# A change to a kernel

A Trainium2 kernel in raw Bass. Each change is traced through the code before it is run; then its result is given, and at the end why.

## The inputs

From the reference program:

~~~python
kernel_name = 'mk_vit_tower_cls_d1_tok_img256_r4_722f26'
~~~

The reference program's inputs, by name, type and shape:

~~~text
x: float32 [4, 64, 128, 64]
cls_tok: float32 [1, 1, 64]
L0_tok_W: float32 [64, 1152]
L0_attn_Wq: float32 [64, 64]
L0_attn_bq: float32 [64]
L0_attn_Wk: float32 [64, 64]
L0_attn_bk: float32 [64]
L0_attn_Wv: float32 [64, 64]
L0_attn_bv: float32 [64]
L0_attn_beta: float32 [2]
L0_ffn_Wg: float32 [64, 8]
L0_ffn_bg: float32 [8]
L0_ffn_W1: float32 [8, 64, 256]
L0_ffn_b1: float32 [8, 256]
L0_ffn_W2: float32 [8, 256, 64]
L0_ffn_b2: float32 [8, 64]
~~~

## The kernel

This version passes the check below. Parts that the changes do not touch are left out, as marked.

~~~python
from contextlib import ExitStack
import numpy as np
import concourse.bass as bass
from concourse import mybir
F32 = mybir.dt.float32
F16 = mybir.dt.float16
ALU = mybir.AluOpType
ACT = mybir.ActivationFunctionType
AX_X = mybir.AxisListType.X
B, C, T, V = 4, 64, 128, 64
PATCH, STRIDE = 16, 8
NP = T // STRIDE
NBLK = NP + 1
NF = 2 * (PATCH // 2 + 1)
D = 64
SEQ = V * NP
TILES = SEQ // 128
# ... lines 18 to 32 left out
def build(nc, x, cls_tok, wf, wqk, wv, beta, wg, bg, w1, b1, w2, b2,
          dft, ident, qtab, ktab, negmask, before, sel, out):
    ctx = ExitStack()
    with ctx:
        def sb(name, shape, dt=F32):
            return ctx.enter_context(nc.sbuf_tensor(name, shape, dt))
        def sem(name):
            return ctx.enter_context(nc.semaphore(name))
        xs = sb("xs", [128, B * XB])
        def later(first, n):
            assert first + n <= B * XB
            return xs[:, first:first + n]
        AD, AE = ALL * D, ALL * E * E
        P32 = later(4 * SEQ, 2 * SEQ).rearrange("p (r n) -> p r n", r=2)
        Phi, Plo = (later(2 * SEQ * k, 2 * SEQ).bitcast(F16).rearrange("p (r n) -> p r n", r=4) for k in range(2))
        hid_first = later(0, 4 * SEQ).rearrange("p (r n) -> p r n", r=4)
        wspread = later(4 * SEQ, 2 * SEQ).rearrange("p (r n) -> p r n", r=2)
        own = 6 * SEQ
        diff = later(own + AD, AE).rearrange("p (t e f) -> p t e f", e=E, f=E)
        equal = later(own + AD + AE, AE).rearrange("p (t e f) -> p t e f", e=E, f=E)
        wcur = later(own + AD + 2 * AE, AD // 2).bitcast(F16).rearrange("p (t g e) -> p t g e", g=2, e=32)
# ... lines 54 to 60 stand in the diff
        dft_sb = sb("dft_sb", [OG * NF, OG * PATCH])
        G = sb("G", [128, 4, 2, 64])
        parts = sb("parts", [128, SEQ])
        FH = parts[:, :].bitcast(F16)
        fold = sb("fold", [128, D])
        fold16 = sb("fold16", [128, D], F16)
        wp_sb = sb("wp_sb", [128, 3 * D])
        WPh = sb("WPh", [128, 3 * D], F16)
        WPl = sb("WPl", [128, 3 * D], F16)
        bp_sb = sb("bp_sb", [128, 3 * D])
        bias16 = sb("bias16", [128, 3 * D], F16)
        ones16 = sb("ones16", [128, 512], F16)
        h_tok = sb("h_tok", [128, B * TILES + 1, D])
        centred = sb("centred", [128, TILES + 1, D])
        squares = sb("squares", [128, TILES + 1, D])
        n32 = sb("n32", [128, TILES + 1, D])
        nt16 = sb("nt16", [128, TILES + 1, 2 * D], F16)
        stats = sb("stats", [128, 5, TILES + 1])
# ... lines 79 to 136 left out
        ps = ctx.enter_context(nc.psum_tensor("ps", [128, 8, 512], F32))
        def banks(first, count=1):
            return ps[:, first:first + count, :].rearrange("p b n -> p (b n)")
# ... lines 140 to 166 left out
        tok_done = sem("tok_done")
        tok_copied = sem("tok_copied")
        n1_squared = sem("n1_squared")
        n1_sumsq = sem("n1_sumsq")
        n1_var = sem("n1_var")
        n1_rstd = sem("n1_rstd")
        n1_scaled = sem("n1_scaled")
        n1_hi = sem("n1_hi")
        n1_lo = sem("n1_lo")
        cls_hi = sem("cls_hi")
        cls_lo = sem("cls_lo")
        proj_w_hi = sem("proj_w_hi")
# ... lines 179 to 185 stand in the diff
        ln_sumsq = sem("ln_sumsq")
        ln_var = sem("ln_var")
        ln_rstd = sem("ln_rstd")
        ln_done = sem("ln_done")
        norm_T = sem("norm_T")
        xT_copied = sem("xT_copied")
        qk_done = sem("qk_done")
# ... lines 193 to 199 stand in the diff
        k_hi = sem("k_hi")
        k_lo = sem("k_lo")
        v_done = sem("v_done")
        v_lo = sem("v_lo")
        side_full = [sem("side_full0"), sem("side_full1")]
        side_free = [sem("side_free0"), sem("side_free1")]
        m_ready = sem("m_ready")
        mcls_max = sem("mcls_max")
        first_full = sem("first_full")
        first_free = sem("first_free")
        mcls_ready = sem("mcls_ready")
        score_done = sem("score_done")
# ... lines 212 to 324 left out
                engine.dma_start(to[:, FIRST:NP, :], src[:, FIRST:NP, :]).then_inc(x_landed[b], 16)
            else:
                engine.dma_start(to[:, 0:NP, :], src).then_inc(x_landed[b], 16)
        def blocks_of(b):
            return xs[:, b * XB:(b + 1) * XB].rearrange("p (j q v) -> p j q v", q=4, v=V)
        def last_step(b):
            return blocks_of(b)[64:128, NP - 1, 3:4, :].broadcast_to([64, 4, V])
        def norm_banks(k):
            return banks(6 if k == B else 4, 2)
        def value_bank(b):
            return {B - 2: 2, B - 1: 6}.get(b, 4)
        def row_of(b, k):
# ... lines 337 to 344 stand in the diff
            return 2 * (t % 4) + t // 4
        def first_pair(i):
            return 2 if i in (1, 3, 6) else 6
        block = ctx.enter_context(nc.Block())
        @block.sync
        def _(sp):
            sp.dma_start(wf_sb[:, :, :], wf.rearrange("p (r n) -> p r n", n=128)).then_inc(emb_w_landed, 16)
            load_half(sp, 0, 0)
            for g in range(2):
                sp.dma_start(wp_sb[64 * g:64 * g + 64, 0:2 * D], wqk[0:D, :]).then_inc(proj_w_landed, 16)
                sp.dma_start(wp_sb[64 * g:64 * g + 64, 2 * D:3 * D], wv[0:D, :]).then_inc(proj_w_landed, 16)
            sp.wait_ge(bias_cleared, 1)
# ... lines 357 to 385 left out
            with sp.Fori(0, B - 1) as b:
                sp.wait_ge(tokens_done, b + 1)
                sp.dma_start(out[bass.ds(b, 1), 1:SEQ + 1, :].rearrange("a (i p) d -> p (a i) d", p=128),
                             h_tok[:, bass.ds(b * TILES, TILES), :]).then_inc(stored, 16)
            for k in range(2):
                sp.wait_ge(tokens_done, B + k)
                sp.dma_start(out[B - 1, 1 + 512 * k:513 + 512 * k, :].rearrange("(i p) d -> p i d", p=128),
                             h_tok[:, (B - 1) * TILES + 4 * k:(B - 1) * TILES + 4 * k + 4, :]).then_inc(stored, 16)
            sp.wait_ge(stored, 16 * (B + 2))
        @block.scalar
        def _(act):
# ... lines 397 to 400 left out
            act.dma_start(h_tok[0:CROWS, B * TILES, :], cls_tok[0].broadcast_to([CROWS, D])).then_inc(cls_landed, 16)
            act.dma_start(qtab_sb[96:128, :], qtab).then_inc(aug_landed, 16)
            act.dma_start(qcol[96:128, 0:1], beta).then_inc(aug_landed, 16)
            act.dma_start(qcol[96:128, 1:2], negmask).then_inc(aug_landed, 16)
            load_half(act, 1, 1)
            act.wait_ge(emb_w_summed, 1)
            for o, m, summed in G_PARTS:
                nc.scalar.activation(G[64:128, :, :, o:o + m], summed(1), ACT.Copy).then_inc(emb_w_ready, 1)
            def square(k, rows, tiles):
                act.wait_ge(ln_centred, k + 1)
                nc.scalar.activation(squares[0:rows, 0:tiles, :], centred[0:rows, 0:tiles, :], ACT.Square, scale=D ** -0.5).then_inc(ln_squared, 1)
            def copy_parts(b):
                act.wait_ge(emb_done, b + 1)
# ... lines 414 to 427 stand in the diff
            def take_transposed(k, n):
                act.wait_ge(norm_T, k + 1)
                nc.scalar.activation(xT[:, 0:n], norm_banks(k)[:, 0:n], ACT.Copy).then_inc(xT_copied, 1)
            def project_queries_hi(k, cols, n):
                act.wait_ge(qk_done, k + 1)
                nc.scalar.activation(QB[0:64, cols], banks(6, 2)[0:64, 0:n], ACT.Copy, scale=QSCALE / WSCALE).then_inc(q_hi, 1)
            def project_keys_hi(k, cols, n):
                act.wait_ge(qk_done, k + 1)
                nc.scalar.activation(KB[64:128, cols], banks(6, 2)[64:128, 0:n], ACT.Copy, scale=1 / WSCALE).then_inc(k_hi, 1)
            def project_hi(k, cols, n):
                project_queries_hi(k, cols, n)
                project_keys_hi(k, cols, n)
            def last_columns(h):
                return slice((B - 1) * SEQ + 512 * h, (B - 1) * SEQ + 512 * h + 512)
            def project_last_hi(h):
                act.wait_ge(qk_done, B + 1 + h)
                nc.scalar.activation(QB[0:64, last_columns(h)], ps[0:64, 6 + h, :], ACT.Copy, scale=QSCALE / WSCALE).then_inc(q_hi, 1)
                nc.scalar.activation(KB[64:128, last_columns(h)], ps[64:128, 6 + h, :], ACT.Copy, scale=1 / WSCALE).then_inc(k_hi, 1)
            def project_hi_again(k, cols):
                act.wait_ge(q_hi, k + 1)
                nc.scalar.activation(QA[0:64, cols], QB[0:64, cols], ACT.Copy).then_inc(hi_again, 1)
                act.wait_ge(k_hi, k + 1)
                nc.scalar.activation(KA[0:64, cols], KB[64:128, cols], ACT.Copy).then_inc(hi_again, 1)
            def values_hi(b):
                act.wait_ge(v_done, b + 2)
                nc.scalar.activation(Vh[:, b * TILES:(b + 1) * TILES, 0:D], ps[:, value_bank(b), :].rearrange("p (t d) -> p t d", d=D),
                                     ACT.Copy, scale=1 / WSCALE).then_inc(v_hi, 1)
# ... lines 455 to 459 left out
            nc.scalar.activation(WPh[:, :], wp_sb[:, :], ACT.Copy, scale=WSCALE).then_inc(proj_w_hi, 1)
            nc.scalar.activation(bias16[:, :], bp_sb[:, :], ACT.Copy, scale=WSCALE).then_inc(proj_w_hi, 1)
# ... lines 462 to 465 left out
            nc.scalar.activation(Vc[:, 0:D], ps[0:CROWS, 4, 0:D], ACT.Copy, scale=1 / WSCALE).then_inc(v_hi, 1)
            copy_parts(0)
            load_half(act, 3, 1)
            square_first(0)
            take_tokens(0)
            split_high(0)
            def split_weights():
                act.wait_ge(ffn_w_landed, 96)
                nc.scalar.activation(WA[:, :], w1f[:, 0:E * H], ACT.Copy, scale=WSCALE).then_inc(w1_hi, 1)
                act.wait_ge(gate_w_landed, 64)
                nc.scalar.activation(GA[:, :], wgf[:, :], ACT.Copy, scale=WSCALE).then_inc(w1_hi, 1)
                act.wait_ge(b2_landed, 64)
                nc.scalar.activation(B2A[:, :, :], b2f[:, :, :], ACT.Copy).then_inc(b2_hi, 1)
            for b in range(1, B - 1):
# ... lines 480 to 483 left out
                square_first(b)
# ... lines 485 to 490 left out
            def row_of_maxima(b):
                for k in range(2):
                    act.wait_ge(side_full[k], side(b, "row", k))
                    row, bank = row_of(b, k)
                    nc.scalar.activation(QA[64:65, b * SEQ + 512 * k:b * SEQ + 512 * k + 512], ps[row:row + 1, bank, :],
                                         ACT.Copy).then_inc(side_free[k], 1)
# ... lines 497 to 499 left out
            def exponentials(b):
                for t in range(TILES):
                    act.wait_ge(score_done, b * TILES + t + 1)
                    act.wait_ge(hi_used, b * TILES + t + 1)
                    nc.scalar.activation(Phi[:, t % PART_RING, :], banks(2 * (t % 2), 2), ACT.Exp).then_inc(phi_done, 1)
                    if b == 0 and t == 0:
                        project_keys_hi(B - 1, batch_cols(B - 2), SEQ)
                    elif b == 0 and t == TILES - 2:
                        split_high(B - 1)
                    elif b == B - 1 and t == 3:
                        square(N2, 128, TILES)
                    elif b == B - 1 and t == TILES - 2:
                        class_exponentials()
                    elif b == B - 1 and t == TILES - 1:
                        take_norm(0)
                    if b * TILES + t >= P_RING:
                        act.wait_ge(*low_of(*divmod(b * TILES + t - P_RING, TILES)))
                    nc.scalar.activation(P32[:, t % P_RING, :], banks(2 * (t % 2), 2), ACT.Exp).then_inc(exp_done, 1)
# ... lines 518 to 524 stand in the diff
                        project_last_hi(0)
                        project_last_hi(1)
                    if t == TILES - 2 and b < B - 1:
                        row_of_maxima(b + 1)
                        class_key(b + 1)
                    if b == B - 2 and t == TILES - 1:
                        values_hi(B - 1)
            def class_exponentials():
                act.wait_ge(consts_set, 5)
                act.wait_ge(cq_scored, 1)
                nc.scalar.activation(Pz32[:, :], ps[:, 6, 0:B * TILES], ACT.Exp).then_inc(cq_exp, 1)
                nc.scalar.activation(diagonal(Pzh), ps[:, 6, 0:B * TILES].rearrange("p (b t) -> p b t", b=B), ACT.Exp).then_inc(cq_exp, 1)
                nc.scalar.activation(Pzc[:, :], ps[0:1, 6, B * TILES:B * TILES + B], ACT.Exp).then_inc(cq_exp, 1)
            def take_norm(c):
                act.wait_ge(n2_T, c + 1)
                nc.scalar.activation(FA[:, tokens_of(c)], banks(6, 2)[:, 0:128 * tile_count(c)], ACT.Copy).then_inc(f_hi, 1)
            def take_weights(c):
                act.wait_ge(w1_lo, 4)
                act.wait_ge(wT_done, c + 1)
                nc.scalar.activation(weights_of(c), ps[:, 6, :] if c < B else ps[0:64, 6, 0:B], ACT.Copy).then_inc(wT_copied, 1)
# ... lines 545 to 547 left out
            def copy_spread(b, p):
# ... lines 549 to 551 left out
                nc.scalar.activation(wspread[:, p % 2, :], banks(6, 2), ACT.Copy).then_inc(spread_copied, 1)
# ... lines 553 to 558 left out
            def gelu(b, x):
# ... lines 560 to 564 left out
                nc.scalar.activation(hid(x), banks(2 * (x % 2), 2), ACT.Gelu,
                                     bias=b1_sb[:, n:n + 1], scale=1.0 / WSCALE).then_inc(gelu_done, 1)
# ... lines 567 to 602 left out
            act.wait_ge(ocls_step, 4)
            act.dma_start(out[:, 0, :], h_tok[0:B, B * TILES, :]).then_inc(stored, 16)
        @block.vector
        def _(dve):
            nc.vector.memset(h_tok[:, B * TILES, :], 0.0).then_inc(clstok_cleared, 1)
            nc.vector.memset(b2f[:, :, :], 0.0).then_inc(b2_cleared, 1)
            nc.vector.memset(QA[64:96, :], 0.0).then_inc(ones_set, 1)
            nc.vector.memset(Vh[:, :, D:D + 1], 1.0).then_inc(ones_set, 1)
            nc.vector.memset(Vl[:, :, D:D + 1], 0.0).then_inc(ones_set, 1)
            nc.vector.memset(Vc[:, D:D + 1], 1.0).then_inc(ones_set, 1)
            dve.wait_ge(ident_landed, 16)
            nc.vector.tensor_copy(ident16[:, :], ic[:, 0:128]).then_inc(ident16_set, 1)
            nc.vector.tensor_tensor(fold[:, :], ic[:, 0:D], ic[:, D:2 * D], ALU.add).then_inc(ident16_set, 1)
# ... lines 616 to 624 stand in the diff
            def pad(b):
                dve.wait_ge(x_landed[b], 32)
                for h in range(2):
                    nc.vector.tensor_copy(blocks_of(b)[64 * h:64 * h + 64, NP, :, :], last_step(b)).then_inc(padded, 1)
            def spread(a, shape):
                return a.unsqueeze(2).broadcast_to(shape)
            def norm_centre(k, src, rows, tiles):
                r, s = slice(0, rows), slice(0, tiles)
                nc.vector.tensor_reduce(stats[r, 0, s], src, AX_X, ALU.add).then_inc(ln_sum, 1)
                dve.wait_ge(ln_sum, k + 1)
                nc.vector.scalar_tensor_tensor(centred[r, s, :], spread(stats[r, 0, s], [rows, tiles, D]), -1.0 / D, src,
                                               ALU.mult, ALU.add).then_inc(ln_centred, 1)
            def norm_variance(k, rows, tiles):
                r, s = slice(0, rows), slice(0, tiles)
                dve.wait_ge(ln_squared, k + 1)
                nc.vector.tensor_reduce(stats[r, 2, s], squares[r, s, :], AX_X, ALU.add).then_inc(ln_sumsq, 1)
            def norm_scale(k, rows, tiles, to):
                r, s = slice(0, rows), slice(0, tiles)
                dve.wait_ge(ln_rstd, k + 1)
                nc.vector.tensor_tensor(to, centred[r, s, :], spread(stats[r, 4, s], [rows, tiles, D]), ALU.mult).then_inc(ln_done, 1)
            dve.wait_ge(cls_landed, 16)
            norm_centre(0, h_tok[0:CROWS, B * TILES:ALL, :], CROWS, 1)
            norm_variance(0, CROWS, 1)
            norm_scale(0, CROWS, 1, n32[0:CROWS, 0:1, :])
            dve.wait_ge(ln_done, 1)
            nc.vector.tensor_copy(nt16[0:CROWS, 0, 0:D], n32[0:CROWS, 0, :]).then_inc(cls_hi, 1)
            dve.wait_ge(cls_hi, 1)
            nc.vector.tensor_tensor(nt16[0:CROWS, 0, D:2 * D], n32[0:CROWS, 0, :], nt16[0:CROWS, 0, 0:D], ALU.subtract).then_inc(cls_lo, 1)
            pad(0)
            dve.wait_ge(proj_w_hi, 2)
            nc.vector.scalar_tensor_tensor(WPl[:, :], wp_sb[:, :], WSCALE, WPh[:, :], ALU.mult, ALU.subtract).then_inc(proj_w_lo, 1)
            nc.vector.scalar_tensor_tensor(bias16[32:64, :], bp_sb[32:64, :], WSCALE, bias16[32:64, :], ALU.mult, ALU.subtract).then_inc(proj_w_lo, 1)
            dve.wait_ge(aug_landed, 48)
            nc.vector.tensor_scalar(qtab_sb[96:128, :], qtab_sb[96:128, :], qcol[96:128, 0:1], None, ALU.mult).then_inc(qaug_scaled, 1)
# ... lines 659 to 661 left out
            nc.vector.scalar_tensor_tensor(QA[96:128, 0:SEQ], qhi[96:128, 0:SEQ], qcol[96:128, 1:2],
                                           qtab_sb[96:128, 0:SEQ], ALU.mult, ALU.add).then_inc(qaug_ready, 1)
            nc.vector.scalar_tensor_tensor(QA[96:128, CLS:COLS], qhi[96:128, SEQ:SEQ + B], qcol[96:128, 1:2],
                                           qtab_sb[96:128, SEQ:SEQ + B], ALU.mult, ALU.add).then_inc(qaug_ready, 1)
# ... lines 666 to 673 left out
            def project_queries_low(k, cols, n):
                dve.wait_ge(q_hi, k + 1)
                nc.vector.scalar_tensor_tensor(QB[64:128, cols], banks(6, 2)[0:64, 0:n], QSCALE / WSCALE, QB[0:64, cols],
                                               ALU.mult, ALU.subtract).then_inc(q_lo, 1)
            def project_keys_low(k, cols, n):
                dve.wait_ge(k_hi, k + 1)
                nc.vector.scalar_tensor_tensor(KB[0:64, cols], banks(6, 2)[64:128, 0:n], 1 / WSCALE, KB[64:128, cols],
                                               ALU.mult, ALU.subtract).then_inc(k_lo, 1)
# ... lines 682 to 684 left out
            def project_last_low(h):
                cols = slice((B - 1) * SEQ + 512 * h, (B - 1) * SEQ + 512 * h + 512)
                dve.wait_ge(q_hi, B + 1 + h)
                nc.vector.scalar_tensor_tensor(QB[64:128, cols], ps[0:64, 6 + h, :], QSCALE / WSCALE, QB[0:64, cols],
                                               ALU.mult, ALU.subtract).then_inc(q_lo, 1)
                dve.wait_ge(k_hi, B + 1 + h)
                nc.vector.scalar_tensor_tensor(KB[0:64, cols], ps[64:128, 6 + h, :], 1 / WSCALE, KB[64:128, cols],
                                               ALU.mult, ALU.subtract).then_inc(k_lo, 1)
            def third_values_hi():
                dve.wait_ge(v_done, B)
                nc.vector.tensor_scalar(Vh[:, (B - 2) * TILES:(B - 1) * TILES, 0:D], ps[:, value_bank(B - 2), :].rearrange("p (t d) -> p t d", d=D),
                                        1 / WSCALE, None, ALU.mult).then_inc(v_hi_third, 1)
            def values_low(b):
                if b == B - 2:
                    dve.wait_ge(v_hi_third, 1)
                else:
                    dve.wait_ge(v_hi, b + 2 if b < B - 2 else b + 1)
                tiles = slice(b * TILES, (b + 1) * TILES)
                nc.vector.scalar_tensor_tensor(Vl[:, tiles, 0:D], ps[:, value_bank(b), :].rearrange("p (t d) -> p t d", d=D), 1 / WSCALE,
                                               Vh[:, tiles, 0:D], ALU.mult, ALU.subtract).then_inc(v_lo, 1)
# ... lines 705 to 720 stand in the diff
                dve.wait_ge(n1_hi, b + 1)
                nc.vector.tensor_tensor(nt16[:, 0:TILES, D:2 * D], n32[:, 0:TILES, :], nt16[:, 0:TILES, 0:D], ALU.subtract).then_inc(n1_lo, 1)
            def first_class_scores():
                dve.wait_ge(first_full, 1)
                nc.vector.tensor_copy(mpart[:, :, 2], ps[:, 1, 0:TILES]).then_inc(mcls_max, 1)
                nc.vector.tensor_copy(mcls[:, 2:3], ps[:, 1, TILES:TILES + 1]).then_inc(first_free, 1)
            def first_maxima(i):
                dve.wait_ge(first_full, 2 + i)
                pair = first_pair(i)
# ... lines 730 to 743 stand in the diff
            split_low(1)
            for i in range(1, 4):
# ... lines 746 to 753 stand in the diff
            split_low(2)
            for i in range(6, TILES):
                first_maxima(i)
            def class_key(b):
                dve.wait_ge(side_full[0], side(b, "class", 0))
                dve.wait_ge(ckey_less, b)
                nc.vector.tensor_copy(mpart[:, :, 2], ps[:, 6, 0:TILES]).then_inc(side_free[0], 1)
            def class_key_rows(b):
                dve.wait_ge(side_full[0], side(b, "key", 0) + (b == B - 1))
                if b:
                    dve.wait_ge(hi_used, PART_RING + (b - 1) * TILES + CLASS_AT[b - 1] + 2)
                nc.vector.tensor_copy(ckeyT[:, :], ps[0:CROWS, 6, 0:128]).then_inc(side_free[0], 1)
# ... lines 766 to 770 left out
            def all_maxima(b):
# ... lines 772 to 779 left out
                nc.vector.tensor_tensor(ckey[:, 0, :], mpart[:, :, 2], mneg[:, :], ALU.add).then_inc(ckey_less, 1)
# ... lines 781 to 793 left out
            def normalise(b):
# ... lines 795 to 798 left out
                for i in range(TILES):
                    tokens = h_tok[:, b * TILES + i, :]
                    last = nc.vector.scalar_tensor_tensor(tokens, sums[:, i // 4, i % 4, 0:D], rden[:, i:i + 1], tokens, ALU.mult, ALU.add)
                last.then_inc(acc_free, 1)
            def second_centre(c, tiles=TILES):
                dve.wait_ge(acc_free, c + 2)
                norm_centre(N2 + c, h_tok[:, c * TILES:c * TILES + tiles, :], 128, tiles)
            def second_scale(c, tiles=TILES):
                norm_scale(N2 + c, 128, tiles, n32[:, 0:tiles, :])
# ... lines 808 to 810 left out
                nc.vector.tensor_copy(nt16[:, 0:tiles, 0:D], n32[:, 0:tiles, :]).then_inc(n2_hi, 1)
                dve.wait_ge(n2_hi, c + 1)
                nc.vector.tensor_tensor(nt16[:, 0:tiles, D:2 * D], n32[:, 0:tiles, :], nt16[:, 0:tiles, 0:D], ALU.subtract).then_inc(n2_lo, 1)
# ... lines 814 to 819 left out
            def gate_ranks(q):
# ... lines 821 to 825 left out
                step(q, 1, nc.vector.scalar_tensor_tensor(lg, ps[:, gate_bank(q), 0:E * n].rearrange("p (t e) -> p t e", e=E), 1.0 / WSCALE,
                                                          bg_sb[:, :].unsqueeze(1).broadcast_to([128, n, E]), ALU.mult, ALU.add))
# ... lines 828 to 831 left out
                step(q, 5, nc.vector.scalar_tensor_tensor(flat(equal), flat(diff), 0.0, before_sb[:, :].unsqueeze(1).broadcast_to([128, n, E * E]),
                                                          ALU.is_equal, ALU.mult))
                step(q, 6, nc.vector.scalar_tensor_tensor(flat(diff), flat(diff), 0.0, flat(equal), ALU.is_gt, ALU.add))
                step(q, 7, nc.vector.tensor_reduce(rank[:, s, :], diff[:, s, :, :], AX_X, ALU.add))
                step(q, 8, nc.vector.scalar_tensor_tensor(expd[:, s, :], rank[:, s, :], 1.0, chosen[:, s, :], ALU.is_equal, ALU.mult))
                step(q, 9, nc.vector.tensor_reduce(csum[:, 0, s], expd[:, s, :], AX_X, ALU.add))
            def gate_weights(q):
# ... lines 839 to 841 left out
                step(q, 10, nc.vector.scalar_tensor_tensor(expd[:, s, :], rank[:, s, :], 1.0, csum[:, 1, s].unsqueeze(2).broadcast_to([128, n, E]),
                                                           ALU.is_equal, ALU.mult))
                step(q, 11, nc.vector.scalar_tensor_tensor(chosen[:, s, :], rank[:, s, :], 0.0, expd[:, s, :], ALU.is_equal, ALU.add))
                step(q, 12, nc.vector.tensor_scalar(csum[:, 0, s], csum[:, 1, s], 1.0, None, ALU.add))
                step(q, 13, nc.vector.reciprocal(csum[:, 2, s], csum[:, 0, s]))
                step(q, 14, nc.vector.tensor_tensor(weights[:, s, :], chosen[:, s, :], csum[:, 2, s].unsqueeze(2).broadcast_to([128, n, E]), ALU.mult))
# ... lines 848 to 852 left out
                dve.wait_ge(exp_done, b * TILES + t + 1 + SCORE_RING)
                dve.wait_ge(lo_used, b * TILES + t + 1)
                nc.vector.tensor_tensor(Plo[:, t % PART_RING, :], P32[:, t % P_RING, :], Phi[:, t % PART_RING, :],
                                        ALU.subtract).then_inc(plo_vector, 1)
            def low_parts(b, first, last):
                for t in range(first, last):
                    if (b, t) in LOW_ON_VECTOR:
                        low_part(b, t)
            dve.sem_inc(acc_free, 1)
            all_maxima(0)
            third_values_hi()
            values_low(2)
# ... lines 865 to 871 stand in the diff
            for b in range(B - 1):
                if b:
                    normalise(b - 1)
                if b == 1:
                    project_last_low(0)
                    project_last_low(1)
                tile_maxima(b + 1, 1, 2)
# ... lines 879 to 885 stand in the diff
                all_maxima(b + 1)
                if b == 0:
                    split_low(3)
                if b + 2 < B:
                    class_key(b + 2)
                    tile_maxima(b + 2, 0, 1)
                if b < B - 2:
                    low_parts(b, TILES - 1, TILES)
                split_class_key(b + 1)
                if b == B - 2:
                    low_parts(b, TILES - 1, TILES)
            values_low(3)
# ... lines 898 to 912 left out
            mine = h_tok[0:B, B * TILES, :]
# ... lines 914 to 916 left out
            nc.vector.scalar_tensor_tensor(mine, ps[0:B, 7, 0:D], rcls[:, :], mine, ALU.mult, ALU.add).then_inc(cq_added, 1)
# ... lines 918 to 924 left out
            def add_tokens(b):
                tokens = h_tok[:, b * TILES:(b + 1) * TILES, :]
                dve.wait_ge(fold_done, b + 1)
                nc.vector.tensor_tensor(tokens, ps[:, 6, :].rearrange("p (t d) -> p t d", d=D), tokens, ALU.add).then_inc(tokens_done, 1)
            def class_bias():
                dve.wait_ge(hcls_done, 1)
                nc.vector.scalar_tensor_tensor(hcls[:, :, :], ps[:, 7, 0:HT * B].rearrange("p (n c) -> p n c", c=B), 1.0 / WSCALE,
                                               b1_sb[:, :].unsqueeze(2).broadcast_to([128, HT, B]), ALU.mult, ALU.add).then_inc(hcls_biased, 1)
            def class_token():
                dve.wait_ge(ocls_done, 1)
                nc.vector.tensor_tensor(ocls[:, :, :], ps[0:B, 7, :].rearrange("p (e d) -> p e d", d=D),
                                        weights[0:B, B * TILES, :].unsqueeze(2).broadcast_to([B, E, D]), ALU.mult).then_inc(ocls_step, 1)
                nc.vector.tensor_tensor(mine, ps[0:B, 6, 0:D], mine, ALU.add).then_inc(ocls_step, 1)
                dve.wait_ge(ocls_step, 2)
                nc.vector.tensor_reduce(scls[:, :], ocls[:, :, :].rearrange("p e d -> p d e"), AX_X, ALU.add).then_inc(ocls_step, 1)
                dve.wait_ge(ocls_step, 3)
                nc.vector.tensor_tensor(mine, mine, scls[:, :], ALU.add).then_inc(ocls_step, 1)
            def term(b, p):
# ... lines 943 to 950 left out
                for k in range(2):
                    part = slice(512 * k, 512 * k + 512)
                    nc.vector.tensor_tensor((eterm if p else esum)[:, part], ps[:, 4 + k, :], wspread[:, p % 2, part], ALU.mult).then_inc(term_ready, 1)
# ... lines 954 to 1007 left out
            for k in range(2):
                part = slice(512 * k, 512 * k + 512)
                nc.vector.tensor_tensor(eterm[:, part], ps[:, 4 + k, :], wspread[:, p % 2, part], ALU.mult).then_inc(term_ready, 1)
                dve.wait_ge(term_ready, 2 * B * PAIRS - 1 + k)
                nc.vector.tensor_tensor(esum[:, part], esum[:, part], eterm[:, part], ALU.add).then_inc(sum_ready, 1)
            for k in range(2):
                tokens = h_tok[:, (B - 1) * TILES + 4 * k:(B - 1) * TILES + 4 * k + 4, :]
                dve.wait_ge(fold_done, B + k)
                nc.vector.tensor_tensor(tokens, ps[:, 6 + k, 256 * k:256 * k + 256].rearrange("p (t d) -> p t d", d=D), tokens,
                                        ALU.add).then_inc(tokens_done, 1)
        @block.gpsimd
        def _(pool):
# ... lines 1020 to 1026 left out
            def rstd(k, rows, tiles):
                pool.wait_ge(ln_sumsq, k + 1)
                r, s = slice(0, rows), slice(0, tiles)
                nc.gpsimd.tensor_tensor(stats[r, 3, s], stats[r, 2, s], epsilon[r, s], ALU.add).then_inc(ln_var, 1)
                pool.wait_ge(ln_var, k + 1)
                nc.gpsimd.tensor_tensor(stats[r, 4, s], stats[r, 3, s], minus_half[r, s], ALU.pow).then_inc(ln_rstd, 1)
            pool.wait_ge(consts_set, 5)
            rstd(0, CROWS, 1)
            def first_rstd(b):
                pool.wait_ge(n1_sumsq, b + 1)
                nc.gpsimd.tensor_tensor(stats[:, 3, 0:TILES], stats[:, 2, 0:TILES], epsilon[:, 0:TILES], ALU.add).then_inc(n1_var, 1)
                pool.wait_ge(n1_var, b + 1)
                nc.gpsimd.tensor_tensor(stats[:, 4, 0:TILES], stats[:, 3, 0:TILES], minus_half[:, 0:TILES], ALU.pow).then_inc(n1_rstd, 1)
# ... lines 1040 to 1044 left out
            nc.gpsimd.tensor_tensor(own_hi[:, :], ident16[0:CROWS, 0:TILES], ident16[0:CROWS, 2 * TILES:CROWS], ALU.add).then_inc(vc_own, 1)
# ... lines 1046 to 1049 left out
            nc.gpsimd.tensor_tensor(vsel[:, :, :], own_hi[:, :].unsqueeze(2).broadcast_to(by_tile),
                                    vch[:, :].unsqueeze(1).broadcast_to(by_tile), ALU.mult).then_inc(vc_spread, 1)
            pool.wait_ge(vc_lo, 1)
            nc.gpsimd.tensor_tensor(vsel_lo[:, :, :], ident16[0:CROWS, TILES:2 * TILES].unsqueeze(2).broadcast_to(by_tile),
                                    vcl[:, :].unsqueeze(1).broadcast_to(by_tile), ALU.mult).then_inc(vc_spread, 1)
            pool.wait_ge(vc_spread, 2)
            nc.gpsimd.tensor_tensor(vsel[:, :, :], vsel[:, :, :], vsel_lo[:, :, :], ALU.add).then_inc(vc_ready, 1)
# ... lines 1057 to 1059 left out
            for k in range(0, E * H, 512):
                part = slice(k, k + 512)
                nc.gpsimd.tensor_scalar(w1f[:, part], w1f[:, part], WSCALE, None, ALU.mult).then_inc(w1_scaled, 1)
# ... lines 1063 to 1066 left out
            def split_gate_weights():
                pool.wait_ge(w1_hi, 2)
                nc.gpsimd.tensor_scalar(wgf[:, :], wgf[:, :], WSCALE, None, ALU.mult).then_inc(gate_w_scaled, 1)
# ... lines 1070 to 1092 left out
            pool.wait_ge(n1_scaled, B)
# ... lines 1094 to 1100 left out
            rstd(N2, 128, TILES)
            low_parts(B - 1, 3, TILES)
            gate_power(0)
            rstd(N2 + 1, 128, TILES)
            def add_term(b, p):
                pool.wait_ge(term_ready, 2 * (b * PAIRS + p + 1))
                nc.gpsimd.tensor_tensor(esum, esum, eterm, ALU.add).then_inc(sum_ready, 1)
            rstd(N2 + 2, 128, TILES)
# ... lines 1109 to 1111 left out
            for b in range(1, B):
                add_term(b - 1, PAIRS - 1)
                gate_power(b + 1)
                if b == 1:
                    rstd(N2 + 3, 128, TILES + 1)
# ... lines 1117 to 1119 left out
        def _(pe):
# ... lines 1121 to 1134 left out
                    pe.wait_ge(x0_first, 32)
                    for i in range(8):
                        embed_step(0, i, 0, NP // 2)
                pe.wait_ge(x_landed[b], 32)
                for i in range(8):
                    if i == 4:
                        pe.wait_ge(padded, 2 * b + 2)
                    for work in at.get(i, ()):
                        work()
                    last = embed_step(b, i, *((NP // 2, NP // 2) if b == 0 else ()))
                last.then_inc(emb_done, 1)
            def sum_halves(b):
                pe.wait_ge(parts_copied, b + 1)
# ... lines 1148 to 1157 stand in the diff
                if k == B:
                    pe.wait_ge(n1_lo, k)
                    for h in range(2):
                        pe.wait_ge(side_free[h], side(2, 0, h))
                elif k:
                    pe.wait_ge(n1_lo, k)
                    pe.wait_ge(v_hi, k)
                    pe.wait_ge(v_lo, k - 1)
                else:
                    pe.wait_ge(cls_lo, 1)
                for i in range(tiles):
                    last = nc.tensor.matmul(norm_banks(k)[:, 128 * i:128 * i + rows], nt16[0:rows, at_half(i), :], ident16[0:rows, 0:rows], start=True, stop=True)
# ... lines 1170 to 1206 left out
                    nc.tensor.matmul(ps[32 * b:32 * b + 1, 1, TILES:TILES + 1], QA[:, CLS:CLS + 1], KA[:, CLS:CLS + 1], start=True, stop=True)
                class_key_scores(0, 1).then_inc(first_full, 1)
            def class_key_scores(b, bank):
                for i in range(TILES):
                    for g, (KX, QX) in enumerate(((KA, QA), (KB, QB))):
                        last = nc.tensor.matmul(ps[:, bank, i:i + 1], QX[:, b * SEQ + 128 * i:b * SEQ + 128 * i + 128], KX[:, CLS:CLS + 1],
                                                start=(g == 0), stop=(g == 1))
                return last
            def first_scores_of_tile(i):
                pair = first_pair(i)
                before = max([j for j in range(i) if first_pair(j) == pair], default=None)
                if i == 0:
# ... lines 1219 to 1231 stand in the diff
                for k in range(2):
                    ins = nc.tensor.matmul(ps[:, pair + k, :], QA[:, 128 * i:128 * i + 128], KA[:, 512 * k:512 * k + 512], start=True, stop=True)
                ins.then_inc(first_full, 1)
            def tile(i):
                return lambda: first_scores_of_tile(i)
            pe.wait_ge(emb_w_ready, 6)
            pe.wait_ge(ident_landed, 16)
            pe.wait_ge(ident16_set, 3)
            pe.wait_ge(ones_set, 5)
            def class_projections():
                pe.wait_ge(proj_w_lo, 2)
# ... lines 1243 to 1249 stand in the diff
            sum_halves(1)
            embed(2, {3: [first_class_scores, tile(0)], 5: [tile(1)], 6: [tile(2)], 7: [lambda: transposed(2, TILES, 128), tile(3)]})
            pe.wait_ge(first_free, 4)
            project_queries_keys(2, SEQ)
            project_values(2, TILES, 128)
            pe.wait_ge(first_free, 5)
            sum_halves(2)
            embed(3, {2: [tile(4)], 4: [tile(5)], 5: [tile(6)], 6: [tile(7)], 7: [lambda: transposed(3, TILES, 128)]})
            def cols(b, t, n):
                return bass.ds(b * SEQ + t, n)
            def own(b, turn, bank):
                before_it = side(b, turn, bank) - 1
# ... lines 1262 to 1290 left out
                for g, (KX, QX) in enumerate(((KA, QA), (KB, QB))):
                    for k in range(2):
                        last = nc.tensor.matmul(ps[:, pair + k, :], KX[:, cols(b, 128 * t, 128)], QX[:, cols(b, 512 * k, 512)],
                                                start=(g == 0), stop=(g == 1))
                    if g == 0:
                        for h in between:
                            tile_turn(b + 1, h)
                last.then_inc(score_done, 1)
            def sum_tile(i):
                return ps[:, 4 + i // 4, (D + 1) * (i % 4):(D + 1) * (i % 4 + 1)]
            def values_high(b, t):
                pe.wait_ge(phi_done, b * TILES + t + 1)
# ... lines 1303 to 1309 stand in the diff
                                                start=(t == 0 and i % 4 == 0 and g == 0), stop=False, skip_group_check=True)
                last.then_inc(hi_used, 1)
            def values_low(b, t):
                pe.wait_ge(*low_of(b, t))
                for i in range(TILES):
                    last = nc.tensor.matmul(sum_tile(i), Plo[:, t % PART_RING, 128 * i:128 * i + 128], Vh[:, bass.ds(b * TILES + t, 1), :],
                                            start=False, stop=(t == TILES - 1), skip_group_check=True)
                last.then_inc(lo_used, 1)
            def class_values(b):
                pe.wait_ge(side_free[0], side(b, "key", 0))
                pe.wait_ge(vc_ready, 1)
                for i in range(TILES):
# ... lines 1322 to 1326 left out
            def attend(b):
                more = b < B - 1
                for t in range(TILES):
# ... lines 1330 to 1349 left out
                    if b == 1 and t == 1:
                        values_low(b, 0)
# ... lines 1352 to 1376 left out
                    if t > 0 and not (b == 1 and t == 1):
                        values_low(b, t - 1)
# ... lines 1379 to 1392 left out
                values_low(b, TILES - 1)
            def transposed_norm(c):
                pe.wait_ge(n2_lo, min(c, B - 1) + 1)
                for i in range(tile_count(c)):
                    last = nc.tensor.matmul(banks(6, 2)[:, 128 * i:128 * i + 128], nt16[:, i if c < B else TILES, :], ident16[:, :], start=True, stop=True)
# ... lines 1398 to 1637 left out
    before = (np.arange(E)[None, :] < np.arange(E)[:, None]).astype(np.float32).reshape(1, E * E)
# ... lines 1639 to 1644 left out
def kernel(x, cls_tok, L0_tok_W, L0_attn_Wq, L0_attn_bq, L0_attn_Wk, L0_attn_bk, L0_attn_Wv, L0_attn_bv, L0_attn_beta,
# ... lines 1646 to 1669 left out
    aps = {k: nc.dram_tensor(f"{k}_dram", v.shape, mybir.dt.from_np(v.dtype), kind="ExternalInput").ap() for k, v in arrays.items()}
    out = nc.dram_tensor("out_dram", (B, SEQ + 1, D), F32, kind="ExternalOutput").ap()
# ... lines 1672 to 1674 left out
~~~

## The check

Each version is built for the chip and then run in the instruction-level simulator with its race detector on. The run must end, and the outputs must be finite and agree with the reference within bounds. A version can fail by a data race, a semaphore race, a deadlock, NaN or inf, wrong values, a read of memory that it has not written, or a refusal by the build. The simulator fills memory that was never written with NaN and refuses most reads of bytes that still belong to an earlier tile.

## Change 1, to the kernel above

~~~diff
--- before.py
+++ after.py
@@ -54,7 +54,7 @@
         esum = later(own + 2 * AD + 2 * AE, SEQ)
         eterm = later(own + 2 * AD + 2 * AE + SEQ, SEQ)
         esplit = eterm.bitcast(F16).rearrange("p (g n) -> p g n", g=2)
-        ic = sb("ic", [128, 2 * 128])
+        ic = sb("ic", [128, 128 + 2])
         ident32 = ic[:, 0:128]
         ident16 = sb("ident16", [128, 128], F16)
         wf_sb = sb("wf_sb", [OG * NF, OGROUPS, 128])
@@ -179,7 +179,6 @@
         proj_w_lo = sem("proj_w_lo")
         bias_cleared = sem("bias_cleared")
         centring_set = sem("centring_set")
-        centring_ready = sem("centring_ready")
         ln_sum = sem("ln_sum")
         ln_centred = sem("ln_centred")
         ln_squared = sem("ln_squared")
@@ -193,7 +192,8 @@
         hi_again = sem("hi_again")
         hi_first = sem("hi_first")
         hi_moved = [sem(f"hi_moved{b}") for b in range(1, B)]
-        last_centred = sem("last_centred")
+        n1_mean = sem("n1_mean")
+        n1_centred = sem("n1_centred")
         v_hi_third = sem("v_hi_third")
         q_hi = sem("q_hi")
         q_lo = sem("q_lo")
@@ -337,8 +337,12 @@
             return (64, 6 + k) if b else (64 * k, 0)
         def parts_of(b):
             return parts[:, 512 * (b % 2):512 * (b % 2) + 512]
-        def summed_tokens(b, kind):
-            return banks(4 if b == B - 1 else 2, 2).rearrange("p (j s h d) -> p s j h d", j=4, s=2, h=2)[:, kind]
+        def token_banks(b):
+            return banks(4 if b == B - 1 else 2, 2).rearrange("p (j x) -> p j x", j=4)
+        def summed_tokens(b):
+            return token_banks(b)[:, :, 0:128].rearrange("p j (h d) -> p j h d", h=2)
+        def summed_means(b):
+            return token_banks(b)[:, :, 128:130]
         def by_half(tiles):
             return tiles.rearrange("p (j h) d -> p j h d", h=2)
         def at_half(t):
@@ -414,14 +418,11 @@
                 by_token = parts_of(b).rearrange("p (v n) -> p n v", n=NP)
                 nc.scalar.activation(by_token, ps[:, b % 2, :].rearrange("p (n v) -> p n v", n=NP), ACT.Copy).then_inc(parts_copied, 1)
             def square_first(b):
-                act.wait_ge(tok_done, b + 1)
-                nc.scalar.activation(by_half(squares[:, 0:TILES, :]), summed_tokens(b, 1), ACT.Square, scale=D ** -0.5).then_inc(n1_squared, 1)
-            def square_last():
-                act.wait_ge(last_centred, 1)
+                act.wait_ge(n1_centred, b + 1)
                 nc.scalar.activation(squares[:, 0:TILES, :], centred[:, 0:TILES, :], ACT.Square, scale=D ** -0.5).then_inc(n1_squared, 1)
             def take_tokens(b):
-                act.wait_ge(tok_done, b + 1)
-                nc.scalar.activation(h_tok[:, b * TILES:(b + 1) * TILES, :].rearrange("p (h j) d -> p j h d", h=2), summed_tokens(b, 0), ACT.Copy).then_inc(tok_copied, 1)
+                act.wait_ge(n1_centred, b + 1)
+                nc.scalar.activation(h_tok[:, b * TILES:(b + 1) * TILES, :].rearrange("p (h j) d -> p j h d", h=2), summed_tokens(b), ACT.Copy).then_inc(tok_copied, 1)
             def split_high(b):
                 act.wait_ge(n1_scaled, b + 1)
                 nc.scalar.activation(nt16[:, 0:TILES, 0:D], n32[:, 0:TILES, :], ACT.Copy).then_inc(n1_hi, 1)
@@ -518,7 +519,7 @@
                     if b == 0 and t == 0:
                         take_tokens(B - 1)
                     elif b == 0 and t == 1:
-                        square_last()
+                        square_first(B - 1)
                     elif b == 1 and t == 0:
                         take_transposed(B, SEQ)
                     elif b == 1 and t == 1:
@@ -616,9 +617,7 @@
             nc.vector.tensor_tensor(fold16[:, :], ic[:, 0:D], ic[:, D:2 * D], ALU.add).then_inc(ident16_set, 1)
             for a in range(2):
                 for g in range(2):
-                    nc.vector.memset(ic[64 * a:64 * a + 64, 128 + 64 * g:192 + 64 * g], -1.0 / D if a == g else 0.0).then_inc(centring_set, 1)
-            dve.wait_ge(centring_set, 4)
-            nc.vector.tensor_tensor(ic[:, 128:256], ic[:, 128:256], ic[:, 0:128], ALU.add).then_inc(centring_ready, 1)
+                    nc.vector.memset(ic[64 * a:64 * a + 64, 128 + g:129 + g], -1.0 / D if a == g else 0.0).then_inc(centring_set, 1)
             dve.wait_ge(emb_w_summed, 1)
             for o, m, summed in G_PARTS:
                 nc.vector.tensor_copy(G[0:64, :, :, o:o + m], summed(0)).then_inc(emb_w_ready, 1)
@@ -705,16 +704,16 @@
             def sum_squares(b):
                 dve.wait_ge(n1_squared, b + 1)
                 nc.vector.tensor_reduce(stats[:, 2, 0:TILES], squares[:, 0:TILES, :], AX_X, ALU.add).then_inc(n1_sumsq, 1)
+            def centre_first(b):
+                dve.wait_ge(tok_done, b + 1)
+                nc.vector.tensor_copy(stats[:, 0, 0:TILES].rearrange("p (h j) -> p j h", h=2), summed_means(b)).then_inc(n1_mean, 1)
+                dve.wait_ge(n1_mean, b + 1)
+                if b:
+                    dve.wait_ge(n1_scaled, b)
+                nc.vector.tensor_tensor(by_half(centred[:, 0:TILES, :]), summed_tokens(b), by_half(spread(stats[:, 0, 0:TILES], [128, TILES, D])),
+                                        ALU.add).then_inc(n1_centred, 1)
             def scale_first(b):
                 dve.wait_ge(n1_rstd, b + 1)
-                dve.wait_ge(tok_copied, b + 1)
-                rstd = by_half(spread(stats[:, 4, 0:TILES], [128, TILES, D]))
-                nc.vector.tensor_tensor(by_half(n32[:, 0:TILES, :]), summed_tokens(b, 1), rstd, ALU.mult).then_inc(n1_scaled, 1)
-            def centre_last():
-                dve.wait_ge(tok_copied, B)
-                nc.vector.tensor_copy(by_half(centred[:, 0:TILES, :]), summed_tokens(B - 1, 1)).then_inc(last_centred, 1)
-            def scale_last():
-                dve.wait_ge(n1_rstd, B)
                 nc.vector.tensor_tensor(n32[:, 0:TILES, :], centred[:, 0:TILES, :], spread(stats[:, 4, 0:TILES], [128, TILES, D]),
                                         ALU.mult).then_inc(n1_scaled, 1)
             def split_low(b):
@@ -730,14 +729,16 @@
                 nc.vector.tensor_reduce(mpart[:, i, 0:2], ps[:, pair:pair + 2, :], AX_X, ALU.max).then_inc(first_free, 1)
             project_low(0, slice(CLS, COLS), B)
             pad(1)
+            centre_first(0)
             sum_squares(0)
             scale_first(0)
             split_low(0)
             pad(2)
             first_hi_again()
             project_low(1, slice(0, SEQ), SEQ)
+            centre_first(1)
+            values_low(0)
             sum_squares(1)
-            values_low(0)
             first_class_scores()
             scale_first(1)
             first_maxima(0)
@@ -746,8 +747,9 @@
                 first_maxima(i)
             pad(3)
             project_low(2, slice(SEQ, 2 * SEQ), SEQ)
+            centre_first(2)
+            values_low(1)
             sum_squares(2)
-            values_low(1)
             first_maxima(4)
             scale_first(2)
             first_maxima(5)
@@ -865,7 +867,7 @@
             project_queries_low(3, slice(2 * SEQ, 3 * SEQ), SEQ)
             split_class_key(0)
             project_keys_low(3, slice(2 * SEQ, 3 * SEQ), SEQ)
-            centre_last()
+            centre_first(B - 1)
             class_key(1)
             tile_maxima(1, 0, 1)
             sum_squares(3)
@@ -879,7 +881,7 @@
                 class_key_rows(b)
                 if b == 0:
                     tile_maxima(1, 2, 4)
-                    scale_last()
+                    scale_first(B - 1)
                     tile_maxima(1, 4, TILES)
                 else:
                     tile_maxima(b + 1, 2, TILES)
@@ -1148,10 +1150,9 @@
                 if b == B - 1:
                     pe.wait_ge(xT_copied, B)
                 elif b:
-                    pe.wait_ge(n1_scaled, b)
                     pe.wait_ge(tok_copied, b)
                 for j in range(4):
-                    last = nc.tensor.matmul(ps[:, (4 if b == B - 1 else 2) + j // 2, 256 * (j % 2):256 * (j % 2) + 256], parts_of(b)[:, 128 * j:128 * j + 128], ic[:, :],
+                    last = nc.tensor.matmul(ps[:, (4 if b == B - 1 else 2) + j // 2, 256 * (j % 2):256 * (j % 2) + 130], parts_of(b)[:, 128 * j:128 * j + 128], ic[:, :],
                                             start=True, stop=True)
                 last.then_inc(tok_done, 1)
             def transposed(k, tiles, rows):
@@ -1219,13 +1220,11 @@
                     pe.wait_ge(q_lo, 2)
                     pe.wait_ge(k_lo, 2)
                 elif i == 1:
-                    pe.wait_ge(n1_scaled, 2)
                     pe.wait_ge(tok_copied, 2)
                 elif i == 4:
                     pe.wait_ge(q_lo, 3)
                     pe.wait_ge(k_lo, 3)
                 elif i == 6:
-                    pe.wait_ge(n1_scaled, 3)
                     pe.wait_ge(tok_copied, 3)
                 else:
                     pe.wait_ge(first_free, before + 2)
@@ -1243,7 +1242,7 @@
                 project_queries_keys(0, B)
                 project_values(0, 1, CROWS)
             embed(0, {3: [lambda: transposed(0, 1, CROWS)], 6: [class_projections]})
-            pe.wait_ge(centring_ready, 1)
+            pe.wait_ge(centring_set, 4)
             embed(1, {1: [lambda: sum_halves(0)], 7: [lambda: transposed(1, TILES, 128)]})
             project_queries_keys(1, SEQ)
             project_values(1, TILES, 128)
@@ -1303,7 +1302,7 @@
                 if t == 0:
                     pe.wait_ge(acc_free, b + 1)
                     pe.wait_ge(v_lo, b + 1)
-                    pe.wait_ge(last_centred, 1)
+                    pe.wait_ge(n1_centred, B)
                 for i in range(TILES):
                     for g, VX in enumerate((Vh, Vl)):
                         last = nc.tensor.matmul(sum_tile(i), Phi[:, t % PART_RING, 128 * i:128 * i + 128], VX[:, bass.ds(b * TILES + t, 1), :],
~~~

### Trace

1. The diff, in order.
- `ic` shrinks from [128, 256] to [128, 130].
- Semaphores `centring_ready` and `last_centred` go; `n1_mean` and `n1_centred` arrive.
- `summed_tokens(b)` now reads columns 0:128 of each 256-column group, and `summed_means(b)` reads columns 128:130. Banks are 2-3 for b = 0..2 and 4-5 for b = 3.
- ACT: `square_first` reads `centred` after `n1_centred`. `take_tokens` waits on `n1_centred` instead of `tok_done`. `square_last` is gone.
- DVE: four one-column memsets; the add is dropped.
- DVE: `centre_first` is new, `scale_first` reads `centred`, and `centre_last`/`scale_last` go.
- DVE call order: `centre_first(0..3)` inserted, `values_low` moved before `sum_squares`.
- PE: `n1_scaled` waits are dropped in `sum_halves` and before tiles 1 and 6, and the sum matmul has N = 130.
- PE: `centring_set` >= 4 replaces `centring_ready`; `values_high` waits `n1_centred` >= B instead of `last_centred`.

2. Are the two mean columns written and correct? The memsets write rows 64a..64a+63 of column 128+g with -1/64 when a == g, else 0. All 128 rows of both columns are covered. A matmul computes `lhsT.T @ rhs`, so output column 128+g is minus the mean over half g of `parts`. PE waits `centring_set` >= 4, the full count, before `sum_halves(0)`. Each group spans 256·(j%2) to 256·(j%2)+130, at most column 386 of 512, inside one bank. `fold` reads only columns 0:128. This closes.

3. Operand legality of `centre_first`. The copy reads PSUM as [128, 4, 2] and writes `stats` in SBUF. The add has one PSUM tensor, `summed_tokens`, plus a broadcast SBUF one. The PSUM page allows one PSUM tensor input for VectorE. All operands start at partition 0, so no quadrant mismatch arises. DVE to DVE through `stats` has `n1_mean` >= b+1 between. Legal.

4. Which index holds which mean? The write is `stats[:, 0, 0:TILES].rearrange("p (h j) -> p j h", h=2)`, so the mean of (j, h) lands at index 4h+j. The read is `by_half(spread(stats[:, 0, 0:TILES], ...))`, where `by_half` is "p (j h) d", so (j, h) reads index 2j+h.
- j=0, h=0: written 0, read 0, agree.
- j=1, h=0: written 1, but the read index is 2, which holds the mean of j=2, h=0.
- j=0, h=1: written 4, read 1, which holds the mean of j=1, h=0.
- j=3, h=1: written 7, read 7, agree.

5. Could another consumer use the 4h+j order and make this right? `centred` is written by slot 2j+h. `at_half(t)` returns 2·(t%4)+t//4, which for t = 4h+j is 2j+h, so PE takes slots in that order. `stats[:, 2]` and `stats[:, 4]` are reduced from `squares` slot by slot, also 2j+h. Only the mean is permuted. Six of eight slots subtract another token's mean, in every batch. Both centred values and variance are wrong, finite, and feed q, k, v. This is a certain value error, visible at the output comparison.

6. Reuse of `centred`. `centre_first(b)` overwrites it after `n1_scaled` >= b. That scale waited `n1_rstd`, which follows `n1_sumsq` and `n1_squared`, so ACT's read of the earlier `centred` is over. Closed.

7. Banks 2-3, b = 0..2. DVE reads them after `tok_done`. ACT's `take_tokens` reads only after `n1_centred` >= b+1, so the two engines do not meet in one bank. PE's next writer waits `tok_copied` >= b+1: `sum_halves(1)` waits 1, tile 1 waits 2, tile 6 waits 3. `tok_copied` implies `n1_centred`, and `square_first` no longer touches PSUM. Dropping `n1_scaled` is sound here.

8. Deadlock in the new order? DVE at `centre_first(1)` needs `tok_done` 2. `sum_halves(1)` waits `parts_copied` 2 and `tok_copied` 1, and `take_tokens(0)` needs only `n1_centred` 1. `values_low(0)` after it is not required by `sum_halves(1)`; `v_lo` 1 is required by `transposed(2)`, later. `centre_first(2)` has the same shape. The exact ACT order in lines 480-490 is left out. The printed waits show no cycle.

9. Banks 4-5, b = 3. Before the change, `centre_last` opened with `dve.wait_ge(tok_copied, B)`, and PE's `values_high` waited `last_centred` >= 1. That one wait covered both DVE's read and ACT's `take_tokens(3)` read. Now `values_high(0, 0)` waits `phi_done` >= 1, `acc_free` >= 1, `v_lo` >= 1 and `n1_centred` >= 4. None of these follows `take_tokens(3)`.

10. Does ACT order place `take_tokens(3)` earlier? In `exponentials(0)`, t=0 issues the `Phi` exponential (`phi_done` 1), then `project_keys_hi(3)`, then the `P32` exponential (`exp_done`), and only then `take_tokens(B - 1)`. So neither `phi_done` 1 nor that `exp_done` implies it. It waits `n1_centred` >= 4, the same increment that PE waits on.

11. Could DVE's sequence imply it? `n1_centred` 4 comes after `project_keys_low(3)`, which needs `k_hi` 4, issued before `take_tokens(3)`. `acc_free` 1 comes from `dve.sem_inc` right before `all_maxima(0)`, and `v_lo` 1 is from batch 0. No printed edge comes from `tok_copied` 4.

12. What does PE write? `sum_tile(0)` is bank 4 columns 0..64 and `sum_tile(4)` is bank 5, each with `start` at t == 0. ACT reads `summed_tokens(3)`, columns 0:128 and 256:384 of banks 4 and 5. The bytes overlap on all partitions. The PSUM page says a TensorE write and ScalarE read on one bank and quadrant collide, with no arbitration. Both start from one increment, so overlap is likely in time as well as unordered.

13. A hidden wait in lines 1330-1349 could still order them. Score tile t=2 reuses banks 0-1, which needs the first `exp_done`, still ahead of `take_tokens(3)`. Only a wait on the second tile's exponentials would help, and nothing printed requires one before `values_high(0, 0)`.

14. Weighing. The build and PSUM shapes hold, and no deadlock appears. Two faults remain. The unordered read and write of banks 4-5 is met in the middle of the run, at the first `values_high`. The permuted means are certain but show only when outputs are compared. With the race detector on, the expected first failure is the data race on banks 4-5; if an unseen wait closes it, wrong values follow.

Verdict before the run: it fails with a data race (chance of passing: 2 in 100).

### Result

The version failed with a data race.

~~~text
PsumBankConflict: PSUM bank conflict (core 0): PE WRITE(ps) and the earlier Activation READ(ps) both use PSUM bank 4, partitions 0-31, and nothing orders them: the earlier instruction is Activation instruction #56 and engine PE is only synchronized with Activation instructions through #55.
Prior Instruction I-230 : ACT Activation wait:S[n1_centred]>=4 out=[dt.float32@h_tok_set+1536:[[2112, 128], [64, 4], [256, 2], [1, 64]]] in=[dt.float32@ps_set+2048:[[4096, 128], [256, 4], [1, 128]], 0, 1, 0] func=ActivationFunctionType.Copy  update:S[tok_copied]++1
Current Instruction I-2005 :  PE Matmult wait:S[n1_centred]>=4 out=[dt.float32@ps_set+2048:[[4096, 128], [1, 65]]] in=[dt.float16@Vh_set:[[2080, 128], [1, 65]], dt.float16@xs_set:[[34816, 128], [1, 128]]] start_tensor_calc=True stop_tensor_calc=False tile_size=(128, 128) tile_position=(0, 0) 
~~~

## Trying a fix

Step 9 found it: I-230 is `take_tokens(3)` reading bank 4, I-2005 the first `values_high` matmul, both waiting on `n1_centred` >= 4. PE must wait `tok_copied` >= B, the last reader's increment. Step 4's permuted means also need slot order 2j+h.

~~~diff
--- before.py
+++ after.py
@@ -707,5 +707,5 @@
             def centre_first(b):
                 dve.wait_ge(tok_done, b + 1)
-                nc.vector.tensor_copy(stats[:, 0, 0:TILES].rearrange("p (h j) -> p j h", h=2), summed_means(b)).then_inc(n1_mean, 1)
+                nc.vector.tensor_copy(stats[:, 0, 0:TILES].rearrange("p (j h) -> p j h", h=2), summed_means(b)).then_inc(n1_mean, 1)
                 dve.wait_ge(n1_mean, b + 1)
                 if b:
@@ -1303,5 +1303,5 @@
                     pe.wait_ge(acc_free, b + 1)
                     pe.wait_ge(v_lo, b + 1)
-                    pe.wait_ge(n1_centred, B)
+                    pe.wait_ge(tok_copied, B)
                 for i in range(TILES):
                     for g, VX in enumerate((Vh, Vl)):
~~~

`tok_copied` 4 follows ACT's read and, through `n1_centred` 4, DVE's reads, so PE overwrites banks 4-5 last. The old chain already held PE behind `tok_copied` 4, so a new deadlock is unlikely. It also likely orders `normalise` after the `h_tok` copies. Each mean now lands where the add reads it. The remaining risk is a dependence in left-out lines on the waits that the change dropped. Chance of passing: 88 in 100.

The patched version passed the check.

The run confirms that `tok_copied` >= B orders the bank reuse and that no deadlock follows; the patched version was not run on a chip. It cures the race and keeps the mean columns. PE may no longer start the sums beside ACT's last copy, an overlap that was never safe. The rearrange edit makes the slots agree by recount, but no run tested it alone, so it is not proven that the check needs it.

## Why change 1 failed

The deciding rule is that two engines on one PSUM bank and quadrant must be ordered; it comes from the message and from the Trainium skill's page "PSUM — Partial Sum Buffer". Before the change, `centre_last` first did `dve.wait_ge(tok_copied, B)`, so PE's wait on `last_centred` also covered ACT's copy.

On a chip. The same page says that the hardware does not arbitrate: it raises `PSUM_COLLISION` and returns wrong data to readers, and an early PE write replaces sums not yet read. Timing on a chip: not run.

The trace in hindsight. The forecast of a data race was right. Steps 9, 10 and 12 decided it and hold. Steps 8 and 13 rested partly on left-out lines; the message settles step 13, since nothing unseen orders the pair. The word "only" in step 13 is too narrow: a wait on `tok_copied` >= 4, which the patch adds, orders the pair as well. The index arithmetic of step 4 recounts correctly: 4h+j equals 2j+h only for (0,0) and (3,1), so six of eight slots get another token's mean. Step 5 goes further and calls the error "visible at the output comparison", and step 14 expects wrong values once the race is closed. No run shown bears that out: the race came first, and the patched version mended both at once. Wrong slots are certain from the code; an error beyond the check's bounds is not.

To carry over. When a change replaces a semaphore that another engine waits on before reusing a PSUM bank, list every reader of that bank that the old wait covered through its producer's own waits, and check that the new increment, or another wait that this engine passes before the reuse, still follows each of them.
